# Reordering of the sync queue's shear transfers in layer 0's attention phase: start-up sequence and per-head step

A Trainium2 kernel in raw Bass, reviewed for correctness before it was run.

## The reference

~~~python
import numpy as np
import jax
import jax.numpy as jnp
def _softmax(x, axis=-1):
    return jax.nn.softmax(x, axis=axis)
def _gelu(x):
    return jax.nn.gelu(x, approximate=True)
def _silu(x):
    return jax.nn.silu(x)
def _sigmoid(x):
    return jax.nn.sigmoid(x)
def _layernorm(x, axis=-1, eps=1e-05):
    m = jnp.mean(x, axis=axis, keepdims=True)
    v = jnp.var(x, axis=axis, keepdims=True)
    return (x - m) / jnp.sqrt(v + eps)
def _scatter_add(tgt, idx, src, axis=0):
    return tgt.at[idx].add(src)
def _segment_sum(src, seg, n):
    return jax.ops.segment_sum(src, seg, n)
kernel_name = 'mk_seq_postln_d2_jaxref_r8_80314f'
def setup_inputs(seed: int=0):
    np.random.seed(seed)
    _w = jnp.asarray
    def _L0_attn_setup():
        import jax, jax.numpy as jnp
        import numpy as np
        D_MODEL = 128
        N_HEADS = 16
        D_K = D_MODEL // N_HEADS
        MAX_POS = 64
        ATT_SPAN = MAX_POS
        B, T = (4, 128)
        SCALE_FACTOR = 3
        def _heads(y):
            b, t, _ = y.shape
            return y.reshape(b, t, N_HEADS, D_K).transpose(0, 2, 1, 3)
        key = jax.random.key(seed)
        ks = jax.random.split(key, 16)
        init = lambda k, shape: jax.random.normal(k, shape, dtype=jnp.float32) * 0.02
        inp = {'x': jax.random.normal(ks[0], (B, T, D_MODEL), dtype=jnp.float32), 'Wq': init(ks[1], (D_MODEL, D_MODEL)), 'bq': jnp.zeros((D_MODEL,), jnp.float32), 'Wk': init(ks[2], (D_MODEL, D_MODEL)), 'bk': jnp.zeros((D_MODEL,), jnp.float32), 'Wv': init(ks[3], (D_MODEL, D_MODEL)), 'bv': jnp.zeros((D_MODEL,), jnp.float32), 'Wo': init(ks[4], (D_MODEL, D_MODEL)), 'bo': jnp.zeros((D_MODEL,), jnp.float32), 'Wpk': init(ks[5], (D_MODEL, D_MODEL)), 'bpk': jnp.zeros((D_MODEL,), jnp.float32), 'Wpq': init(ks[6], (D_MODEL, D_MODEL)), 'bpq': jnp.zeros((D_MODEL,), jnp.float32), 'rel_emb': init(ks[7], (2 * ATT_SPAN, D_MODEL))}
        return inp
    _L0_attn_in = _L0_attn_setup()
    def _L0_ffn_setup():
        import jax, jax.numpy as jnp
        import numpy as np
        DIM = 128
        def _reference_tuple_inner(x, W_r, W_k, W_v, mu_r, mu_k):
            B, T, C = x.shape
            x_prev = jnp.concatenate([jnp.zeros((B, 1, C), x.dtype), x[:, :-1, :]], axis=1)
            xr = mu_r * x + (1.0 - mu_r) * x_prev
            xk = mu_k * x + (1.0 - mu_k) * x_prev
            r = jax.nn.sigmoid(jnp.einsum('btc,dc->btd', xr, W_r))
            k = jnp.einsum('btc,dc->btd', xk, W_k)
            k_act = jnp.square(jax.nn.relu(k))
            out = r * jnp.einsum('btc,dc->btd', k_act, W_v)
            new_state = x[:, -1, :]
            return (out, new_state)
        key = jax.random.key(seed)
        ks = jax.random.split(key, 6)
        B, T, C = (8, 256, DIM)
        x = jax.random.normal(ks[0], (B, T, C), dtype=jnp.float32)
        s = 1.0 / np.sqrt(C)
        W_r = jax.random.uniform(ks[1], (C, C), jnp.float32, -s, s)
        W_k = jax.random.uniform(ks[2], (C, C), jnp.float32, -s, s)
        W_v = jax.random.uniform(ks[3], (C, C), jnp.float32, -s, s)
        mu_r = jax.random.uniform(ks[4], (C,), jnp.float32)
        mu_k = jax.random.uniform(ks[5], (C,), jnp.float32)
        return {'x': x, 'W_r': W_r, 'W_k': W_k, 'W_v': W_v, 'mu_r': mu_r, 'mu_k': mu_k}
    _L0_ffn_in = _L0_ffn_setup()
    def _L1_attn_setup():
        import jax, jax.numpy as jnp
        import numpy as np
        NUM_HEADS = 16
        def _sinusoid_rel_pos(seq_len, dim):
            pos = jnp.arange(seq_len - 1, -1, -1, dtype=jnp.float32)
            inv_freq = 1.0 / 10000.0 ** (jnp.arange(0, dim, 2, dtype=jnp.float32) / dim)
            ang = pos[:, None] * inv_freq[None, :]
            return jnp.concatenate([jnp.sin(ang), jnp.cos(ang)], axis=-1)
        def _rel_shift(x):
            B, H, S, L = x.shape
            x = jnp.pad(x, ((0, 0), (0, 0), (0, 0), (1, 0)))
            x = x.reshape(B, H, L + 1, S)
            return x[:, :, 1:S + 1, :]
        key = jax.random.key(seed)
        ks = jax.random.split(key, 8)
        B, S, C = (2, 256, 128)
        Dk, Dv, H = (128, 128, NUM_HEADS)
        dk = Dk // H
        scale = 0.02
        return {'x': jax.random.normal(ks[0], (B, S, C), dtype=jnp.float32), 'Wq': jax.random.normal(ks[1], (C, Dk), dtype=jnp.float32) * scale, 'Wk': jax.random.normal(ks[2], (C, Dk), dtype=jnp.float32) * scale, 'Wv': jax.random.normal(ks[3], (C, Dv), dtype=jnp.float32) * scale, 'u': jax.random.normal(ks[4], (H, dk), dtype=jnp.float32) * scale, 'v': jax.random.normal(ks[5], (H, dk), dtype=jnp.float32) * scale, 'Wo': jax.random.normal(ks[6], (Dv, C), dtype=jnp.float32) * scale, 'bo': jnp.zeros((C,), dtype=jnp.float32)}
    _L1_attn_in = _L1_attn_setup()
    def _L1_ffn_setup():
        import jax, jax.numpy as jnp
        import numpy as np
        D_IN, D_HID = (128, 512)
        def _ternary(key, shape):
            return jax.random.randint(key, shape, -1, 2).astype(jnp.float32)
        def _tlin(x, w, s):
            return jnp.einsum('bsi,oi->bso', x, w) * s
        key = jax.random.key(seed)
        ks = jax.random.split(key, 12)
        inv = lambda fan: 1.0 / np.sqrt(fan).astype(np.float32)
        return {'x': jax.random.normal(ks[0], (4, 256, D_IN), dtype=jnp.float32), 'w1_w': _ternary(ks[1], (D_HID, D_IN)), 'w1_s': jax.random.uniform(ks[2], (D_HID,), dtype=jnp.float32) * inv(D_IN), 'w2_w': _ternary(ks[3], (D_HID, D_IN)), 'w2_s': jax.random.uniform(ks[4], (D_HID,), dtype=jnp.float32) * inv(D_IN), 'h1_w': _ternary(ks[5], (D_HID, D_HID)), 'h1_s': jax.random.uniform(ks[6], (D_HID,), dtype=jnp.float32) * inv(D_HID), 'h2_w': _ternary(ks[7], (D_HID, D_HID)), 'h2_s': jax.random.uniform(ks[8], (D_HID,), dtype=jnp.float32) * inv(D_HID), 'w3_w': _ternary(ks[9], (D_IN, D_HID)), 'w3_s': jax.random.uniform(ks[10], (D_IN,), dtype=jnp.float32) * inv(D_HID)}
    _L1_ffn_in = _L1_ffn_setup()
    _d = {'L0_attn_x': _L0_attn_in['x'], 'L0_attn_Wq': _L0_attn_in['Wq'], 'L0_attn_bq': _L0_attn_in['bq'], 'L0_attn_Wk': _L0_attn_in['Wk'], 'L0_attn_bk': _L0_attn_in['bk'], 'L0_attn_Wv': _L0_attn_in['Wv'], 'L0_attn_bv': _L0_attn_in['bv'], 'L0_attn_Wo': _L0_attn_in['Wo'], 'L0_attn_bo': _L0_attn_in['bo'], 'L0_attn_Wpk': _L0_attn_in['Wpk'], 'L0_attn_bpk': _L0_attn_in['bpk'], 'L0_attn_Wpq': _L0_attn_in['Wpq'], 'L0_attn_bpq': _L0_attn_in['bpq'], 'L0_attn_rel_emb': _L0_attn_in['rel_emb'], 'L0_ffn_W_r': _L0_ffn_in['W_r'], 'L0_ffn_W_k': _L0_ffn_in['W_k'], 'L0_ffn_W_v': _L0_ffn_in['W_v'], 'L0_ffn_mu_r': _L0_ffn_in['mu_r'], 'L0_ffn_mu_k': _L0_ffn_in['mu_k'], 'L1_attn_Wq': _L1_attn_in['Wq'], 'L1_attn_Wk': _L1_attn_in['Wk'], 'L1_attn_Wv': _L1_attn_in['Wv'], 'L1_attn_u': _L1_attn_in['u'], 'L1_attn_v': _L1_attn_in['v'], 'L1_attn_Wo': _L1_attn_in['Wo'], 'L1_attn_bo': _L1_attn_in['bo'], 'L1_ffn_w1_w': _L1_ffn_in['w1_w'], 'L1_ffn_w1_s': _L1_ffn_in['w1_s'], 'L1_ffn_w2_w': _L1_ffn_in['w2_w'], 'L1_ffn_w2_s': _L1_ffn_in['w2_s'], 'L1_ffn_h1_w': _L1_ffn_in['h1_w'], 'L1_ffn_h1_s': _L1_ffn_in['h1_s'], 'L1_ffn_h2_w': _L1_ffn_in['h2_w'], 'L1_ffn_h2_s': _L1_ffn_in['h2_s'], 'L1_ffn_w3_w': _L1_ffn_in['w3_w'], 'L1_ffn_w3_s': _L1_ffn_in['w3_s']}
    _x0 = _d['L0_attn_x']
    _d['L0_attn_x'] = jax.random.normal(jax.random.fold_in(jax.random.key(seed), 1), (8, 512, 128), dtype=_x0.dtype)
    del _x0
    return _d
def reference(L0_attn_x, L0_attn_Wq, L0_attn_bq, L0_attn_Wk, L0_attn_bk, L0_attn_Wv, L0_attn_bv, L0_attn_Wo, L0_attn_bo, L0_attn_Wpk, L0_attn_bpk, L0_attn_Wpq, L0_attn_bpq, L0_attn_rel_emb, L0_ffn_W_r, L0_ffn_W_k, L0_ffn_W_v, L0_ffn_mu_r, L0_ffn_mu_k, L1_attn_Wq, L1_attn_Wk, L1_attn_Wv, L1_attn_u, L1_attn_v, L1_attn_Wo, L1_attn_bo, L1_ffn_w1_w, L1_ffn_w1_s, L1_ffn_w2_w, L1_ffn_w2_s, L1_ffn_h1_w, L1_ffn_h1_s, L1_ffn_h2_w, L1_ffn_h2_s, L1_ffn_w3_w, L1_ffn_w3_s):
    def _L0_attn_ref(x, Wq, bq, Wk, bk, Wv, bv, Wo, bo, Wpk, bpk, Wpq, bpq, rel_emb):
        import jax, jax.numpy as jnp
        import numpy as np
        D_MODEL = 128
        N_HEADS = 16
        D_K = D_MODEL // N_HEADS
        MAX_POS = 64
        ATT_SPAN = MAX_POS
        B, T = (4, 128)
        SCALE_FACTOR = 3
        def _heads(y):
            b, t, _ = y.shape
            return y.reshape(b, t, N_HEADS, D_K).transpose(0, 2, 1, 3)
        b, t, c = x.shape
        scale = 1.0 / jnp.sqrt(jnp.asarray(D_K * SCALE_FACTOR, x.dtype))
        Q = _heads(x @ Wq.T + bq)
        K = _heads(x @ Wk.T + bk)
        V = _heads(x @ Wv.T + bv)
        rel = jnp.arange(t)[None, :] - jnp.arange(t)[:, None]
        rel_pos = jnp.clip(rel + ATT_SPAN, 0, 2 * ATT_SPAN - 1)
        p2c_pos = jnp.clip(-rel + ATT_SPAN, 0, 2 * ATT_SPAN - 1)
        scores = jnp.einsum('bhqd,bhkd->bhqk', Q, K) * scale
        pos_key = (rel_emb @ Wpk.T + bpk).reshape(2 * ATT_SPAN, N_HEADS, D_K)
        c2p = jnp.einsum('bhqd,shd->bhqs', Q, pos_key) * scale
        c2p = jnp.take_along_axis(c2p, rel_pos[None, None, :, :], axis=-1)
        pos_query = (rel_emb @ Wpq.T + bpq).reshape(2 * ATT_SPAN, N_HEADS, D_K)
        p2c = jnp.einsum('bhkd,shd->bhks', K, pos_query) * scale
        p2c = jnp.take_along_axis(p2c, p2c_pos[None, None, :, :], axis=-1)
        p2c = jnp.swapaxes(p2c, -1, -2)
        scores = scores + c2p + p2c
        probs = jax.nn.softmax(scores, axis=-1)
        ctx = jnp.einsum('bhqk,bhkd->bhqd', probs, V)
        ctx = ctx.transpose(0, 2, 1, 3).reshape(b, t, c)
        return ctx @ Wo.T + bo
    def _L0_ffn_ref(x, W_r, W_k, W_v, mu_r, mu_k):
        import jax, jax.numpy as jnp
        import numpy as np
        DIM = 128
        def _reference_tuple_inner(x, W_r, W_k, W_v, mu_r, mu_k):
            B, T, C = x.shape
            x_prev = jnp.concatenate([jnp.zeros((B, 1, C), x.dtype), x[:, :-1, :]], axis=1)
            xr = mu_r * x + (1.0 - mu_r) * x_prev
            xk = mu_k * x + (1.0 - mu_k) * x_prev
            r = jax.nn.sigmoid(jnp.einsum('btc,dc->btd', xr, W_r))
            k = jnp.einsum('btc,dc->btd', xk, W_k)
            k_act = jnp.square(jax.nn.relu(k))
            out = r * jnp.einsum('btc,dc->btd', k_act, W_v)
            new_state = x[:, -1, :]
            return (out, new_state)
        return _reference_tuple_inner(x, W_r, W_k, W_v, mu_r, mu_k)[0]
    def _L1_attn_ref(x, Wq, Wk, Wv, u, v, Wo, bo):
        import jax, jax.numpy as jnp
        import numpy as np
        NUM_HEADS = 16
        def _sinusoid_rel_pos(seq_len, dim):
            pos = jnp.arange(seq_len - 1, -1, -1, dtype=jnp.float32)
            inv_freq = 1.0 / 10000.0 ** (jnp.arange(0, dim, 2, dtype=jnp.float32) / dim)
            ang = pos[:, None] * inv_freq[None, :]
            return jnp.concatenate([jnp.sin(ang), jnp.cos(ang)], axis=-1)
        def _rel_shift(x):
            B, H, S, L = x.shape
            x = jnp.pad(x, ((0, 0), (0, 0), (0, 0), (1, 0)))
            x = x.reshape(B, H, L + 1, S)
            return x[:, :, 1:S + 1, :]
        B, S, C = x.shape
        H = NUM_HEADS
        dk = Wq.shape[1] // H
        dv = Wv.shape[1] // H
        Q = (x @ Wq).reshape(B, S, H, dk).transpose(0, 2, 1, 3)
        K = (x @ Wk).reshape(B, S, H, dk).transpose(0, 2, 1, 3)
        V = (x @ Wv).reshape(B, S, H, dv).transpose(0, 2, 1, 3)
        r = _sinusoid_rel_pos(S, dk)
        term1 = jnp.einsum('bhqd,bhkd->bhqk', Q, K)
        term2 = jnp.einsum('bhqd,kd->bhqk', Q, r)
        term3 = jnp.einsum('hd,bhkd->bhk', u, K)[:, :, None, :]
        term4 = jnp.einsum('hd,kd->hk', v, r)[None, :, None, :]
        scores = (term1 + term3 + _rel_shift(term2 + term4)) / jnp.sqrt(jnp.asarray(dk, dtype=x.dtype))
        attn = jax.nn.softmax(scores, axis=-1)
        out = jnp.einsum('bhqk,bhkd->bqhd', attn, V).reshape(B, S, H * dv)
        return out @ Wo + bo
    def _L1_ffn_ref(x, w1_w, w1_s, w2_w, w2_s, h1_w, h1_s, h2_w, h2_s, w3_w, w3_s):
        import jax, jax.numpy as jnp
        import numpy as np
        D_IN, D_HID = (128, 512)
        def _ternary(key, shape):
            return jax.random.randint(key, shape, -1, 2).astype(jnp.float32)
        def _tlin(x, w, s):
            return jnp.einsum('bsi,oi->bso', x, w) * s
        h = jax.nn.silu(_tlin(x, w1_w, w1_s)) * _tlin(x, w2_w, w2_s)
        h = jax.nn.gelu(_tlin(h, h1_w, h1_s), approximate=False)
        h = jax.nn.gelu(_tlin(h, h2_w, h2_s), approximate=False)
        return _tlin(h, w3_w, w3_s)
    x = L0_attn_x
    x = _layernorm(x + _L0_attn_ref(x, L0_attn_Wq, L0_attn_bq, L0_attn_Wk, L0_attn_bk, L0_attn_Wv, L0_attn_bv, L0_attn_Wo, L0_attn_bo, L0_attn_Wpk, L0_attn_bpk, L0_attn_Wpq, L0_attn_bpq, L0_attn_rel_emb), axis=-1)
    x = _layernorm(x + _L0_ffn_ref(x, L0_ffn_W_r, L0_ffn_W_k, L0_ffn_W_v, L0_ffn_mu_r, L0_ffn_mu_k), axis=-1)
    x = _layernorm(x + _L1_attn_ref(x, L1_attn_Wq, L1_attn_Wk, L1_attn_Wv, L1_attn_u, L1_attn_v, L1_attn_Wo, L1_attn_bo), axis=-1)
    x = _layernorm(x + _L1_ffn_ref(x, L1_ffn_w1_w, L1_ffn_w1_s, L1_ffn_w2_w, L1_ffn_w2_s, L1_ffn_h1_w, L1_ffn_h1_s, L1_ffn_h2_w, L1_ffn_h2_s, L1_ffn_w3_w, L1_ffn_w3_s), axis=-1)
    return x
_drawn_inputs = setup_inputs
def setup_inputs(seed=0):
    import zlib
    import numpy as np
    out = dict(_drawn_inputs(seed))
    spreads = {'L0_attn_bq': (0.0, 0.8),
     'L0_attn_bk': (0.0, 2.0),
     'L0_attn_bv': (0.0, 0.378),
     'L0_attn_bo': (0.0, 0.1),
     'L0_attn_bpk': (0.0, 2.0),
     'L0_attn_bpq': (0.0, 0.8),
     'L1_attn_bo': (0.0, 0.1)}
    factors = {'L0_attn_Wq': 8.0,
     'L0_attn_Wk': 8.0,
     'L0_attn_Wv': 8.0,
     'L0_attn_Wpk': 8.0,
     'L0_attn_Wpq': 8.0,
     'L0_attn_rel_emb': 8.0,
     'L0_ffn_W_r': 3.216,
     'L0_ffn_mu_r': 6.376,
     'L1_attn_Wq': 8.0,
     'L1_attn_Wk': 8.0,
     'L1_attn_Wv': 8.0,
     'L1_attn_u': 8.0,
     'L1_attn_v': 8.0,
     'L1_attn_Wo': 8.0,
     'L1_ffn_w1_w': 8.0,
     'L1_ffn_w1_s': 8.0,
     'L1_ffn_w2_w': 8.0,
     'L1_ffn_w2_s': 8.0,
     'L1_ffn_h1_w': 8.0,
     'L1_ffn_h1_s': 8.0,
     'L1_ffn_h2_w': 8.0,
     'L1_ffn_h2_s': 8.0,
     'L1_ffn_w3_w': 8.0,
     'L1_ffn_w3_s': 8.0}
    for name, (base, spread) in spreads.items():
        noise = np.random.default_rng([zlib.crc32(name.encode()), seed]).standard_normal(out[name].shape)
        drawn = base * np.exp(spread * noise) if base else spread * noise
        out[name] = jnp.asarray(drawn.astype(out[name].dtype))
    for name, factor in factors.items():
        out[name] = (out[name] * factor).astype(out[name].dtype)
    return out
~~~

## The kernel before

This version passed the check below.

Parts that the change does not touch are left out, as marked.

~~~python
from contextlib import ExitStack
import concourse.bass as bass
from concourse import mybir
F32 = mybir.dt.float32
BF16 = mybir.dt.bfloat16
U32 = mybir.dt.uint32
ALU = mybir.AluOpType
ACT = mybir.ActivationFunctionType
AX = mybir.AxisListType
B, T, C = 8, 512, 128
H = 16
DH = C // H
NT = T // 128
NHEAD = B * H
SPAN = 64
REL = 2 * SPAN
HID = 512
KH = HID // 128
EPS = 1e-5
Q_PART = [0, 0, 0, 1, 1, 2]
K_PART = [0, 1, 2, 0, 1, 0]
NTERM = len(Q_PART)
TERM_RUNS = [(0, 3, 0), (3, 2, 1), (5, 1, 2)]
SR = NTERM * DH
R0 = SR + 3
R1 = 2 * SR
KHI, KLO, QLO, QHI = range(4)
GROUP = 4
NG = NHEAD // GROUP
UNROLL = {0: 8, 1: 12}
FIRST = GROUP
SCORE_AHEAD, EXP_AHEAD = 6, 4
CORR_AHEAD, KEY_AHEAD, LOAD_AHEAD = 4, 6, 7
PITCH_A = SPAN + T + SPAN
PITCH_B = 3 * REL
WIN = 2 * REL
VC = DH + 1
VW = 32
BASE = 32
SCALE = {0: (3 * DH) ** -0.5, 1: DH ** -0.5}
def build(nc, t):
    top = ExitStack()
    with top:
        sems, held = {}, ExitStack()
        def sem(name):
            if name not in sems:
                sems[name] = held.enter_context(nc.semaphore(name))
# ... lines 48 to 62 left out
        bank = [top.enter_context(nc.psum_tensor(f"bank{i}", [128, 512], F32)) for i in range(8)]
        def dram(name, shape, dt):
            return nc.dram_tensor(name, shape, dt, kind="Internal").ap()
# ... lines 66 to 73 left out
        def tables_phase():
            with ExitStack() as ctx:
                def sb(name, shape, dt=F32):
                    return ctx.enter_context(nc.sbuf_tensor(name, shape, dt))
# ... lines 78 to 211 left out
                                             part[p][:, 0:n, KHI:KLO + 1, :].rearrange("c j a t -> c j (a t)")).then_inc(p_out[p], 16)
                                same = bass.AP(part[p][:, :, :, :].tensor, (4 * q + QLO) * T, [[3 * 4 * T, C], [0, n], [1, 2 * T]])
                                sp.dma_start(dst[:, :, QLO:QHI + 1, :].rearrange("c j a t -> c j (a t)"), same).then_inc(p_out[p], 16)
                        load(0, 0)
                        for dst, src in ((wv, t["WvT"]), (wq, t["WqT"]), (wk, t["WkT"])):
                            sp.dma_start(dst[:, :], src).then_inc(w_in, 16)
                        sp.dma_start(bv[:, :], t["bv"].partition_broadcast(128)).then_inc(w_in, 16)
                        load(1, 1)
                        with sp.Fori(0, B // 2 - 1) as i:
                            for p in range(2):
                                step(i, p, True)
                        for p in range(2):
                            step(B // 2 - 1, p, False)
                        for p in range(2):
                            sp.wait_ge(p_out[p], BASE + 16 * n_out * (B // 2))
                    @block.tensor
                    def _(pe):
                        pe.wait_ge(w_in, BASE + 16 * 4)
                        with pe.Fori(0, B // 2) as i:
                            for p in range(2):
                                b = 2 * i + p
                                pe.wait_ge(x_in[p], BASE + 16 * i + 16)
                                pe.wait_ge(p_full, BASE + b - 1)
                                pe.wait_ge(p_v, BASE + b - 1)
                                for n in range(NT):
                                    last = pe.matmul(bank[3 * p + 2][:, n * 128:(n + 1) * 128], xt[p][:, n * 128:(n + 1) * 128], wv[:, :],
                                                     start=True, stop=True)
                                last.then_inc(v_ps, 1)
                                pe.matmul(bank[3 * p][:, :], wq[:, :], xt[p][:, :], start=True, stop=True).then_inc(p_ps, 1)
                                pe.matmul(bank[3 * p + 1][:, :], wk[:, :], xt[p][:, :], start=True, stop=True).then_inc(p_ps, 1)
                    @block.scalar
                    def _(act):
                        with act.Fori(0, B // 2) as i:
                            for p in range(2):
                                b = 2 * i + p
                                act.wait_ge(p_ps, BASE + 2 * b + 2)
                                act.wait_ge(p_rest, BASE + b - 1)
                                for arr, src, scale in ((QLO, 0, SCALE[0]), (QHI, 0, SCALE[0]), (KLO, 1, 1.0), (KHI, 1, 1.0)):
                                    last = nc.scalar.activation(full[p][:, arr, :], bank[3 * p + src][:, :], ACT.Identity,
                                                                bias=bias[:, arr:arr + 1], scale=scale)
                                last.then_inc(p_full, 1)
                                act.wait_ge(p_full, BASE + b + 1)
                                act.wait_ge(p_out[p], BASE + 16 * n_out * i)
                                nc.scalar.copy(part[p][:, 0, :, :], full[p][:, :, :]).then_inc(p_hi, 1)
                    @block.vector
                    def _(v):
                        for p in range(2):
                            v.memset(vt[p][:, :, :, DH:VC], 1.0).then_inc(p_vone, 1)
                        v.wait_ge(p_vone, BASE + 2)
                        v.wait_ge(w_in, BASE + 16 * 4)
                        with v.Fori(0, B // 2) as i:
                            for p in range(2):
                                b = 2 * i + p
                                v.wait_ge(v_ps, BASE + b + 1)
                                v.wait_ge(p_out[p], BASE + 16 * n_out * i)
                                for n in range(NT):
                                    last = v.tensor_tensor(vt[p][:, :, n, 0:DH],
                                                           bank[3 * p + 2][:, n * 128:(n + 1) * 128].rearrange("p (h d) -> p h d", d=DH),
                                                           bv[:, :].rearrange("p (h d) -> p h d", d=DH), ALU.add)
                                last.then_inc(p_v, 1)
                                v.wait_ge(p_hi, BASE + b + 1)
                                v.tensor_tensor(left[p][:, :, :], full[p][:, :, :], part[p][:, 0, :, :], ALU.subtract).then_inc(p_rest, 1)
                                v.wait_ge(p_rest, BASE + b + 1)
                                v.tensor_copy(part[p][:, 1, :, :], left[p][:, :, :]).then_inc(p_mid, 1)
                                v.wait_ge(p_mid, BASE + b + 1)
                                v.tensor_tensor(part[p][:, 2, :, :], left[p][:, :, :], part[p][:, 1, :, :], ALU.subtract).then_inc(p_lo, 1)
        def attention_phase(layer):
            rel = layer == 0
            unroll = UNROLL[layer]
            loops = (NHEAD - FIRST - LOAD_AHEAD) // unroll
            last = NHEAD - FIRST - unroll * loops
            vslots = unroll // GROUP
            with ExitStack() as ctx:
                def sb(name, shape, dt=F32):
                    return ctx.enter_context(nc.sbuf_tensor(f"a{layer}_{name}", shape, dt))
                def s(name):
                    return sem(f"a{layer}_{name}")
                rows = R0 if rel else R1
                stks = sb("stks", [rows, unroll, 4, T], BF16)
                stk = [stks[:, i] for i in range(unroll)]
                vs = [sb(f"vs{i}", [128, GROUP * NT * VC + VW - VC]) for i in range(vslots)]
                prob = [sb(f"prob{i}", [128, NT, T]) for i in range(2)]
                probt = [sb(f"probt{i}", [128, NT, T]) for i in range(unroll)]
                negmax = [sb(f"negmax{i}", [128, NT]) for i in range(2)]
                ident = sb("ident", [128, 128])
                mask = sb("mask", [128, 128], U32)
                outs = sb("outs", [128, T])
                if rel:
                    tabs = sb("tabs", [R0, unroll, 2 * REL], BF16)
                    tab = [tabs[:, i] for i in range(unroll)]
                    keyside = [sb(f"keyside{i}", [128, T]) for i in range(2)]
                    sheared = [sb(f"sheared{i}", [128, T]) for i in range(4)]
                    corr = [sb(f"corr{i}", [128, NT, REL]) for i in range(2)]
                    band = [sb(f"band{i}", [128, NT, WIN]) for i in range(2)]
                score_banks = bank[0:4] if rel else bank[0:3]
                others = bank[4:5] if rel else bank[3:5]
                cbank = bank[7]
                turned_bank = [bank[5], bank[6], bank[6], bank[5]] if rel else [bank[5], bank[6]] * 2
                key_bank, corr_bank = bank[5], bank[6]
                s_const, s_pad, held_off = s("const"), s("pad"), s("held_off")
                stk_in = [s(f"stk_in{i}") for i in range(unroll)]
                v_in = [s(f"v_in{i}") for i in range(vslots)]
                score_mm, fixed, mid_fixed, added, maxed, exped = (s(n) for n in ("score_mm", "fixed", "mid_fixed", "added", "maxed", "exped"))
                turned, copied, pv_mm, out_copied, out_written = (s(n) for n in ("turned", "copied", "pv_mm", "out_copied", "out_written"))
                if rel:
                    key_mm, key_copied, a_written, corr_mm, corr_copied, b_written = (
                        s(n) for n in ("key_mm", "key_copied", "a_written", "corr_mm", "corr_copied", "b_written"))
                    sheared_in = [s(f"sheared_in{i}") for i in range(4)]
                    band_in = [s(f"band_in{i}") for i in range(2)]
                    tab_in, consts_in = ([s(f"{n}_in{i}") for i in range(unroll // GROUP)] for n in ("tab", "consts"))
                poskey_in = s("poskey_in")
                class Head:
                    def __init__(self, i, at):
                        self.i, self.slot = i + at // unroll, at % unroll
                        self.n = unroll * i + at
                    def use(self, ring):
                        return (unroll // ring) * self.i + self.slot // ring
                def tile_banks(h, n):
                    at = NT * h.slot + n
                    return score_banks[at % len(score_banks)], others[at % len(others)]
                def made(n):
                    return min(n, NHEAD) if isinstance(n, int) else n
                def cut(n):
                    return min(T, 128 * n + (REL + SPAN if rel else 128))
                def fix_cols(n):
                    a = 128 * n + (SPAN if rel else 0)
                    return a, min(T, a + 128)
                def mid_cols(n):
                    return 128 * n + 1, min(T, 128 * n + 129)
                def win_cols(n):
                    a, e = 128 * n - SPAN, 128 * n - SPAN + WIN
                    return max(a, 0), min(e, T), max(a, 0) - a
                def hold(q, event, value):
                    q.wait_ge(event, BASE + value)
                    q.sem_inc(held_off, 1)
                per_stk = 16 if rel else 48
                def head_load(sp, h):
                    j, b = h.slot, h.n // H
                    own = bass.ts(h.n % H, DH)
                    if rel:
                        sp.dma_start(stk[j][0:SR, :, :], stack[0][b, :, own, :, :]).then_inc(stk_in[j], 16)
                    else:
                        sp.dma_start(stk[j][0:SR, KLO:QLO + 1, :], stack[1][b, :, own, 0:2, :]).then_inc(stk_in[j], 16)
                        sp.dma_start(stk[j][0:SR, QHI, :], stack[1][b, :, own, 1, :]).then_inc(stk_in[j], 16)
                        sp.dma_start(stk[j][SR:R1, QLO:QHI + 1, :], stack[1][b, :, own, 2:4, :]).then_inc(stk_in[j], 16)
                def tab_load(sp, h):
                    src = table[bass.ds(h.n % H, GROUP)].rearrange("h r c -> r h c")
                    sp.dma_start(tabs[:, h.slot:h.slot + GROUP, :], src).then_inc(tab_in[h.slot // GROUP], 16)
                def consts_load(sp, h):
                    src = consts[bass.ds(h.n % H, GROUP), :, QHI, :].rearrange("h r t -> r h t")
                    sp.dma_start(stks[SR:R0, h.slot:h.slot + GROUP, QHI, :], src).then_inc(consts_in[h.slot // GROUP], 16)
                def shear_a_write(sp, h):
                    hold(sp, key_copied, h.n + 1)
                    sp.dma_start(shear_a[h.slot % 4, :, SPAN:SPAN + T], keyside[h.slot % 2][:, :]).then_inc(a_written, 16)
                def shear_a_read(sp, h):
                    hold(sp, a_written, 16 * (h.n + 1))
                    skew = bass.AP(shear_a.tensor, (h.slot % 4) * 128 * PITCH_A, [[PITCH_A + 1, 128], [1, T]])
                    sp.dma_start(sheared[h.slot % 4][:, :], skew).then_inc(sheared_in[h.slot % 4], 16)
                def shear_b_write(sp, h):
                    hold(sp, corr_copied, h.n + 1)
                    dst = shear_b[h.slot % 4].rearrange("(n p) c -> p n c", p=128)[:, :, REL:2 * REL]
                    sp.dma_start(dst, corr[h.slot % 2][:, :, :]).then_inc(b_written, 16)
                def shear_b_read(sp, h):
                    hold(sp, b_written, 16 * (h.n + 1))
                    skew = bass.AP(shear_b.tensor, (h.slot % 4) * T * PITCH_B + REL,
                                   [[PITCH_B - 1, 128], [128 * PITCH_B, NT], [1, WIN]])
                    sp.dma_start(band[h.slot % 2][:, :, :], skew).then_inc(band_in[h.slot % 2], 16)
                def group_store(sp, h, more):
                    g = h.use(GROUP)
                    hold(sp, out_copied, g + 1)
                    sp.dma_start(heads_out[bass.ts(g, GROUP)], outs[:, :]).then_inc(out_written, 16)
                    if more:
                        sp.dma_start(vs[h.slot // GROUP][:, 0:GROUP * NT * VC], values[g + vslots]).then_inc(v_in[h.slot // GROUP], 16)
                def sync_step(sp, i, j, left, weighed=True):
                    n = unroll * i + j
                    if rel and left > 1:
                        hold(sp, added, 4 * (n + 1))
                        shear_b_read(sp, Head(i, j + 2))
                    if rel and left > 2:
                        shear_b_write(sp, Head(i, j + 3))
                    if rel and left > CORR_AHEAD:
                        shear_a_write(sp, Head(i, j + CORR_AHEAD + 1))
                    if left > LOAD_AHEAD - 1:
                        hold(sp, maxed, 4 * n)
                        head_load(sp, Head(i, j + LOAD_AHEAD))
                    if rel and j % GROUP == 1 and left >= 10:
                        tab_load(sp, Head(i, j + 7))
                    if rel and j % GROUP == GROUP - 1 and left >= 8:
                        hold(sp, maxed, 4 * (n + 1))
                        consts_load(sp, Head(i, j + 5))
                    if rel and left > CORR_AHEAD:
                        shear_a_read(sp, Head(i, j + CORR_AHEAD + 1))
                    if weighed and j % GROUP == GROUP - 1:
                        group_store(sp, Head(i, j + 1 - 2 * GROUP), left >= GROUP * (vslots - 1))
                start_phase()
                with nc.Block() as block:
                    @block.sync
                    def _(sp):
                        if rel:
                            head_load(sp, Head(0, 0))
                            for g in range(unroll // GROUP):
                                tab_load(sp, Head(0, GROUP * g))
                            for g in range(unroll // GROUP):
                                own = slice(GROUP * g, GROUP * g + GROUP)
                                sp.dma_start(stks[SR:R0, own, :, :].rearrange("r h a t -> r h (a t)"),
                                             consts[own].rearrange("h r a t -> r h (a t)")).then_inc(consts_in[g], 16)
                        for g in range(vslots):
                            sp.dma_start(vs[g][:, 0:GROUP * NT * VC], values[g]).then_inc(v_in[g], 16)
                        sp.dma_start(ident[:, :], t["ident"]).then_inc(s_const, 16)
                        sp.dma_start(mask[:, :], t[f"mask{layer}"]).then_inc(s_const, 16)
                        if not rel:
                            every = bass.AP(t["poskey"].tensor, 0, [[T, SR], [0, unroll], [1, T]])
                            sp.dma_start(stks[SR:R1, :, KLO, :], every).then_inc(poskey_in, 16)
                        for j in range(1 if rel else 0, LOAD_AHEAD):
                            head_load(sp, Head(0, j))
                        if rel:
                            for j in range(4):
                                shear_a_write(sp, Head(0, j))
                                shear_a_read(sp, Head(0, j))
                            shear_b_write(sp, Head(0, 0))
                            shear_a_write(sp, Head(0, 4))
                            shear_a_read(sp, Head(0, 4))
                            shear_b_read(sp, Head(0, 0))
                            shear_b_write(sp, Head(0, 1))
                            shear_b_read(sp, Head(0, 1))
                            shear_b_write(sp, Head(0, 2))
                        for j in range(FIRST):
                            sync_step(sp, 0, j, NHEAD, weighed=False)
                        with sp.Fori(0, loops) as i:
                            for j in range(unroll):
                                sync_step(sp, i, FIRST + j, NHEAD)
                        for j in range(last):
                            sync_step(sp, loops, FIRST + j, last - 1 - j)
                        group_store(sp, Head(loops, FIRST + last - GROUP), False)
                        sp.wait_ge(out_written, BASE + 16 * NG)
                    def score_tile(pe, h, n):
                        tile, k = 4 * h.n + n, stk[h.slot]
                        score, other = tile_banks(h, n)
                        q = slice(128 * n, 128 * n + 128)
                        c = cut(n)
                        if n == 0:
                            pe.wait_ge(stk_in[h.slot], BASE + per_stk * (h.i + 1))
                            if rel:
                                pe.wait_ge(consts_in[h.slot // GROUP], BASE + 16 * (h.i + 1))
                        pe.wait_ge(exped, BASE + tile - len(score_banks) + 1)
                        lo = SR if rel else R1
                        pe.matmul(score[:, 0:c], k[0:lo, QLO, q], k[0:lo, KLO, 0:c], start=True, stop=True)
                        khi = KHI if rel else KLO
                        if c < T:
                            pe.matmul(score[:, c:T], k[:, QHI, q], k[:, khi, c:T], start=True, stop=True)
                        pe.wait_ge(fixed if rel else mid_fixed, BASE + tile - len(others) + 1)
                        a, e = fix_cols(n)
                        last = pe.matmul(other[:, 0:e - a], k[:, QHI, q], k[:, khi, a:e], start=True, stop=True)
                        if not rel:
                            a, e = mid_cols(n)
                            last = pe.matmul(other[:, 128:128 + e - a], k[0:SR, QLO, q], k[0:SR, KLO, a:e],
                                             start=True, stop=True)
                        last.then_inc(score_mm, 1)
                    def turn(pe, h, k):
                        if k == 0:
                            pe.wait_ge(exped, BASE + 4 * h.n + 4)
                        if rel and k == 1:
                            pe.wait_ge(corr_copied, BASE + made(h.n + CORR_AHEAD))
                        elif rel and k == 3:
                            pe.wait_ge(key_copied, BASE + made(h.n + KEY_AHEAD + 1))
                        else:
                            pe.wait_ge(copied, BASE + 4 * h.n + (k if rel else k - 1))
                        for n in range(NT):
                            last = pe.transpose(turned_bank[k][:, n * 128:(n + 1) * 128],
                                                prob[h.slot % 2][:, n, k * 128:(k + 1) * 128], ident[:, :])
                        last.then_inc(turned, 1)
                    def weigh(pe, h, k):
                        g = h.slot // GROUP
                        if k == 0:
                            pe.wait_ge(v_in[g], BASE + 16 * (h.i + 1))
                            pe.wait_ge(out_copied, BASE + h.use(GROUP))
                            pe.wait_ge(copied, BASE + 4 * (h.n + GROUP))
                        for j in range(GROUP):
                            at = VC * (NT * j + k)
                            pe.matmul(cbank[32 * j:32 * j + VW, :], vs[g][:, at:at + VW], probt[h.slot + j][:, k, :],
                                      start=(k == 0), stop=(k == NT - 1)).then_inc(pv_mm, 1)
                    def key_side(pe, h):
                        pe.wait_ge(stk_in[h.slot], BASE + per_stk * (h.i + 1))
                        pe.wait_ge(tab_in[h.slot // GROUP], BASE + 16 * (h.i + 1))
                        pe.matmul(key_bank[:, :], tab[h.slot][:, 0:REL], stk[h.slot][:, KLO, :], start=True, stop=True).then_inc(key_mm, 1)
                    def correction(pe, h):
                        pe.wait_ge(sheared_in[h.slot % 4], BASE + 16 * (h.use(4) + 1))
                        for n in range(NT):
                            q = slice(128 * n, 128 * n + 128)
                            pe.matmul(corr_bank[:, q], sheared[h.slot % 4][:, q], ident[:, :], is_transpose=True, start=True, stop=False)
                            last = pe.matmul(corr_bank[:, q], stk[h.slot][0:SR, QLO, q], tab[h.slot][0:SR, REL:2 * REL], start=False, stop=True)
                        last.then_inc(corr_mm, 1)
                    def ahead(i, j, k, tiles):
                        return Head(i, j + (k + tiles) // NT), (k + tiles) % NT
                    def tensor_step(pe, i, j, left, weighed=True):
                        own = Head(i, j)
                        for k in range(NT):
                            if left >= (k + SCORE_AHEAD) // NT:
                                score_tile(pe, *ahead(i, j, k, SCORE_AHEAD))
                            turn(pe, own, k)
                            if k == 0 and weighed:
                                weigh(pe, Head(i, j - j % GROUP - GROUP), j % GROUP)
                            if rel and k == 1 and left >= KEY_AHEAD:
                                pe.wait_ge(copied, BASE + 4 * own.n + 1)
                                key_side(pe, Head(i, j + KEY_AHEAD))
                        if rel and left >= CORR_AHEAD:
                            pe.wait_ge(copied, BASE + 4 * own.n + 3)
                            correction(pe, Head(i, j + CORR_AHEAD))
                    @block.tensor
                    def _(pe):
                        pe.wait_ge(s_const, BASE + 32)
                        if not rel:
                            pe.wait_ge(poskey_in, BASE + 16)
                        if rel:
                            for g in range(unroll // GROUP):
                                pe.wait_ge(consts_in[g], BASE + 16)
                            for j in range(KEY_AHEAD):
                                pe.wait_ge(key_copied, BASE + j)
                                key_side(pe, Head(0, j))
                            for j in range(CORR_AHEAD):
                                pe.wait_ge(corr_copied, BASE + j)
                                correction(pe, Head(0, j))
                            pe.wait_ge(key_copied, BASE + KEY_AHEAD)
                        for n in range(SCORE_AHEAD):
                            score_tile(pe, *ahead(0, 0, 0, n))
                        pe.wait_ge(s_pad, BASE + vslots)
                        for j in range(FIRST):
                            tensor_step(pe, 0, j, NHEAD, weighed=False)
                        with pe.Fori(0, loops) as i:
                            for j in range(unroll):
                                tensor_step(pe, i, FIRST + j, NHEAD)
                        for j in range(last):
                            tensor_step(pe, loops, FIRST + j, last - 1 - j)
                        for k in range(NT):
                            weigh(pe, Head(loops, FIRST + last - GROUP), k)
                    def mix(v, h, n):
                        score, other = tile_banks(h, n)
                        v.wait_ge(score_mm, BASE + 4 * h.n + n + 1)
                        a, e = fix_cols(n)
                        v.sem_inc(held_off, 1)
                        v.copy_predicated(score[:, a:e], mask[:, 0:e - a], other[:, 0:e - a]).then_inc(fixed, 1)
                    def finish(v, h, n):
                        score, other = tile_banks(h, n)
                        v.wait_ge(fixed, BASE + 4 * h.n + n + 1)
                        if rel:
                            if n == 0:
                                v.wait_ge(band_in[h.slot % 2], BASE + 16 * (h.use(2) + 1))
                            a, e, w = win_cols(n)
                            v.tensor_tensor(score[:, a:e], score[:, a:e], band[h.slot % 2][:, n, w:w + e - a], ALU.add).then_inc(added, 1)
                        else:
                            a, e = mid_cols(n)
                            v.sem_inc(held_off, 1)
                            v.copy_predicated(score[:, a:e], ident[:, 0:e - a].bitcast(U32),
                                              other[:, 128:128 + e - a]).then_inc(mid_fixed, 1)
                    def row_max(v, h, n):
                        score, other = tile_banks(h, n)
                        v.wait_ge(added if rel else mid_fixed, BASE + 4 * h.n + n + 1)
                        if n == 0:
                            v.wait_ge(exped, BASE + 4 * (h.n - 1))
                        v.tensor_reduce(negmax[h.slot % 2][:, n:n + 1], score[:, :], AX.X, ALU.max, negate=True).then_inc(maxed, 1)
                    def key_out(v, h):
                        v.wait_ge(key_mm, BASE + h.n + 1)
                        v.wait_ge(a_written, BASE + 16 * (h.n - 1))
                        v.tensor_copy(keyside[h.slot % 2][:, :], key_bank[:, :]).then_inc(key_copied, 1)
                    @block.vector
                    def _(v):
                        for g in range(vslots):
                            v.memset(vs[g][:, GROUP * NT * VC:], 0.0).then_inc(s_pad, 1)
                        v.wait_ge(s_const, BASE + 32)
                        if rel:
                            for j in range(KEY_AHEAD):
                                key_out(v, Head(0, j))
                        for n in range(SCORE_AHEAD):
                            mix(v, *ahead(0, 0, 0, n))
                            if n:
                                row_max(v, *ahead(0, 0, 0, n - 1))
                            finish(v, *ahead(0, 0, 0, n))
                        def vector_step(i, j, left):
                            for k in range(NT):
                                if left >= (k + SCORE_AHEAD) // NT:
                                    mix(v, *ahead(i, j, k, SCORE_AHEAD))
                                if left >= (k + SCORE_AHEAD - 1) // NT:
                                    row_max(v, *ahead(i, j, k, SCORE_AHEAD - 1))
                                if left >= (k + SCORE_AHEAD) // NT:
                                    finish(v, *ahead(i, j, k, SCORE_AHEAD))
                                if rel and k == 1 and left >= KEY_AHEAD:
                                    key_out(v, Head(i, j + KEY_AHEAD))
                        for j in range(FIRST):
                            vector_step(0, j, NHEAD)
                        with v.Fori(0, loops) as i:
                            for j in range(unroll):
                                vector_step(i, FIRST + j, NHEAD)
                        for j in range(last):
                            vector_step(loops, FIRST + j, last - 1 - j)
                    def exp_tile(act, h, n):
                        act.wait_ge(maxed, BASE + 4 * h.n + n + 1)
                        if n == 0:
                            act.wait_ge(turned, BASE + 4 * (h.n - 1))
                        score, _ = tile_banks(h, n)
                        nc.scalar.activation(prob[h.slot % 2][:, n, :], score[:, :], ACT.Exp,
                                             bias=negmax[h.slot % 2][:, n:n + 1]).then_inc(exped, 1)
# ... lines 613 to 626 left out
                    def _(act):
                        if rel:
                            for j in range(CORR_AHEAD):
                                corr_out(act, Head(0, j))
                        for n in range(EXP_AHEAD):
                            exp_tile(act, *ahead(0, 0, 0, n))
                        def scalar_step(i, j, left, weighed=True):
                            own = Head(i, j)
                            for k in range(NT):
                                if left >= (k + EXP_AHEAD) // NT:
                                    exp_tile(act, *ahead(i, j, k, EXP_AHEAD))
                                copy_turned(act, own, k)
                                if k == 1 and weighed and j % GROUP == GROUP - 1:
                                    group_out(act, Head(i, j - j % GROUP - GROUP))
                            if rel and left >= CORR_AHEAD:
                                corr_out(act, Head(i, j + CORR_AHEAD))
                        for j in range(FIRST):
                            scalar_step(0, j, NHEAD, weighed=False)
# ... lines 645 to 650 left out
        def dense_phase(layer):
            first = layer == 0
            with ExitStack() as ctx:
                def sb(name, shape, dt=F32):
                    return ctx.enter_context(nc.sbuf_tensor(f"d{layer}_{name}", shape, dt))
# ... lines 656 to 658 left out
                N_FIRST = 3
# ... lines 660 to 751 left out
                with nc.Block() as block:
# ... lines 753 to 804 left out
                    def _(pe):
# ... lines 806 to 846 left out
                        def step(b, more, load):
# ... lines 848 to 857 left out
                            for m in range(KH):
                                hidden(b, m, bank[m], h1, ha, e["ha"], e["h1_mm"])
                                if more and m == 1:
                                    out_product(b + 1)
                            if more:
                                flip1(b + 1)
                            for m in range(KH):
                                if more and m == 2:
                                    pe.wait_ge(e["summed"], BASE + b + 2)
                                if more and m == 3:
                                    pe.wait_ge(e["xt1"], BASE + b + 2)
                                hidden(b, m, h2_banks[m], h2, hb, e["hb"], e["h2_mm"])
# ... lines 870 to 884 left out
                    def _(p):
                        p.memset(half[:, :], -0.5).then_inc(ready, 1)
                        p.wait_ge(ready, BASE + 1)
                        def step(b, more, load):
                            if more:
# ... lines 890 to 892 left out
                                else:
                                    norm_pool(p, b + 1, 1)
                            if not more and not first:
                                norm_pool(p, b, 2)
                            if first:
# ... lines 898 to 1083 left out
def _tables(np):
# ... lines 1085 to 1100 left out
    return {
        "ident": np.eye(128, dtype=np.float32), "mask0": (c >= p).astype(np.uint32), "mask1": (c >= p + 2).astype(np.uint32),
        "negblock": block, "trig": np.ascontiguousarray(np.tile(trig, (H, 1, 1)).astype(np.float32)),
        "poskey": np.concatenate([bits[i] for i in K_PART]),
    }
def kernel(**inputs):
# ... lines 1107 to 1135 left out
    for n, v in arrays.items():
        dt = BF16 if n == "poskey" else mybir.dt.from_np(v.dtype)
        if n == "poskey":
            t[n] = nc.dram_tensor("in_" + n, v.shape, mybir.dt.uint16, kind="ExternalInput").ap().bitcast(BF16)
        else:
            t[n] = nc.dram_tensor("in_" + n, v.shape, dt, kind="ExternalInput").ap()
    t["out"] = nc.dram_tensor("out_0", (B, T, C), F32, kind="ExternalOutput").ap()
# ... lines 1143 to 1146 left out
~~~

## The change

The change interleaves the two DRAM skew round trips (the key-side "shear_a" one and the correction "shear_b" one) on the sync queue. At start-up each head's `shear_b_write` and `shear_b_read` go out as soon as that head's correction can exist, instead of after all of the first heads' `shear_a` traffic. In the steady step `shear_a_write` moves ahead of the hold on `added`, so that the key-side write no longer stands behind that hold. Waits, buffers and the other engines' programs stay as they were.

~~~diff
--- before.py
+++ after.py
@@ -383,15 +383,15 @@
                     if more:
                         sp.dma_start(vs[h.slot // GROUP][:, 0:GROUP * NT * VC], values[g + vslots]).then_inc(v_in[h.slot // GROUP], 16)
                 def sync_step(sp, i, j, left, weighed=True):
                     n = unroll * i + j
+                    if rel and left > CORR_AHEAD:
+                        shear_a_write(sp, Head(i, j + CORR_AHEAD + 1))
                     if rel and left > 1:
                         hold(sp, added, 4 * (n + 1))
                         shear_b_read(sp, Head(i, j + 2))
                     if rel and left > 2:
                         shear_b_write(sp, Head(i, j + 3))
-                    if rel and left > CORR_AHEAD:
-                        shear_a_write(sp, Head(i, j + CORR_AHEAD + 1))
                     if left > LOAD_AHEAD - 1:
                         hold(sp, maxed, 4 * n)
                         head_load(sp, Head(i, j + LOAD_AHEAD))
                     if rel and j % GROUP == 1 and left >= 10:
@@ -424,18 +424,23 @@
                             sp.dma_start(stks[SR:R1, :, KLO, :], every).then_inc(poskey_in, 16)
                         for j in range(1 if rel else 0, LOAD_AHEAD):
                             head_load(sp, Head(0, j))
                         if rel:
-                            for j in range(4):
-                                shear_a_write(sp, Head(0, j))
-                                shear_a_read(sp, Head(0, j))
+                            shear_a_write(sp, Head(0, 0))
+                            shear_a_read(sp, Head(0, 0))
+                            shear_a_write(sp, Head(0, 1))
                             shear_b_write(sp, Head(0, 0))
+                            shear_a_read(sp, Head(0, 1))
+                            shear_a_write(sp, Head(0, 2))
+                            shear_b_read(sp, Head(0, 0))
+                            shear_b_write(sp, Head(0, 1))
+                            shear_a_read(sp, Head(0, 2))
+                            shear_a_write(sp, Head(0, 3))
+                            shear_b_read(sp, Head(0, 1))
+                            shear_b_write(sp, Head(0, 2))
+                            shear_a_read(sp, Head(0, 3))
                             shear_a_write(sp, Head(0, 4))
                             shear_a_read(sp, Head(0, 4))
-                            shear_b_read(sp, Head(0, 0))
-                            shear_b_write(sp, Head(0, 1))
-                            shear_b_read(sp, Head(0, 1))
-                            shear_b_write(sp, Head(0, 2))
                         for j in range(FIRST):
                             sync_step(sp, 0, j, NHEAD, weighed=False)
                         with sp.Fori(0, loops) as i:
                             for j in range(unroll):
~~~

## The check

The check is the build for the chip, then a run in the instruction-level simulator with its race detector on. The run must end, and the outputs must be finite and agree with the reference within bounds. The ways it can end:

A. it passes
B. a data race: two accesses to the same memory (SBUF, PSUM or DRAM) that nothing orders, a PSUM bank conflict among them
C. a semaphore race: a wait that different increments can meet, or an increment or clear that is not ordered with a wait and can change what the wait sees
D. deadlock or hang: instructions wait on each other for ever, whether the build finds the cycle, the simulator stops, or the run times out
E. NaN or inf turns up in an output or on the way
F. wrong values: finite, but they differ from the reference by more than the check allows
G. a read of memory that was never written or still holds another tile's data, or an access out of bounds
H. the build refuses the kernel: no space, an operand or instruction that the hardware rules do not allow, or a check of the builder such as low-precision accumulation
I. the chip stops the program with an error

## The review, before the run

Only the order of the sync queue's instructions changes. `hold` is a `q.wait_ge` followed by a `q.sem_inc` on `held_off`, so whatever stands behind an unmet hold is not issued. The question is whether every hold can be met by work that does not depend on a later entry of the same queue.

**Start-up, layer 0 (least trusted).** The new order begins a_write 0, a_read 0, a_write 1, b_write 0, a_read 1, a_write 2. All semaphore values below are relative to `BASE`.

- a_write 0 and a_write 1 need `key_copied` at 1 and 2. `key_out` for heads 0 and 1 waits for `a_written` at -16 and 0, so both pass. a_read 0 needs `a_written` at 16, which a_write 0 supplies.
- b_write 0 does `hold(sp, corr_copied, h.n + 1)`, so it needs `corr_copied` at 1. That needs `corr_out` of head 0 on the scalar engine, and so `correction(pe, Head(0, 0))`. The body of `corr_out` is left out, but it can only copy what that matmul made.
- The tensor engine runs its whole key loop before any correction: `for j in range(KEY_AHEAD): pe.wait_ge(key_copied, BASE + j); key_side(...)`, with `KEY_AHEAD` = 6. `key_side` of head 5 waits for `key_copied` at 5, so `key_out` of head 4 must finish first.
- `key_out` has `v.wait_ge(a_written, BASE + 16 * (h.n - 1))`, because `keyside` has two slots. Head 2 needs 16 and head 3 needs 32, which a_writes 0 and 1 give. Head 4 needs 48, which needs a_write 2.
- a_write 2 stands behind b_write 0 on the sync queue.

The cycle is closed. Sync waits for `corr_copied` = 1. The tensor engine waits at `key_side(5)` for `key_copied` = 5 and has reached only 4. Vector waits in `key_out(4)` for `a_written` = 48 and has only 32. Scalar waits in its first `corr_out`. No other instruction shown raises `a_written`, and the reads raise `sheared_in` instead.

In the old order a_writes 0 to 3 preceded b_write 0, so `a_written` reached 64. That covers even head 5's `key_out`. The diff leaves the tensor and vector start-up loops unchanged, so nothing breaks the cycle.

**Steady step.** `shear_a_write` of head n+5 needs `key_copied` at n+6.
- Vector makes that in step n-1 after k = 1, when it has finished tiles only up to head n. The band of head n was read in sync step n-2.
- That `key_out` needs `a_written` at 16·(n+4), covered by a_write n+3 in sync step n-2.

Moving the write ahead of the `added` hold therefore makes no cycle by itself.

**Reuse of buffers.**
- `shear_a[h.slot % 4]`: the write of head n+5 overwrites head n+1's region. For n of 1 and more, `key_side(n+5)` comes after `correction(n+1)` on the tensor engine, and that correction waited for `sheared_in`; for n = 0, the write of head 5 stands behind b_write 1 on the sync queue, whose hold implies correction 1. Safe.
- At start-up, a_write 4 over head 0's region is still behind b_write 0, whose hold implies correction 0. a_read 4 into `sheared[0]` is ordered the same way. Safe if reached.
- `keyside` slots are guarded by `a_written`.
- `shear_b_read` keeps its `added` hold before refilling a `band` slot, and each a_read still follows its a_write's completion.

**Counts and the rest.** Each head's four transfers are still issued once, with the same increments. Shapes, access patterns, dtypes, PSUM banks and numerics are untouched. Layer 1 skips every `rel` branch. The tables phase before this one is unchanged. The queue stalls before any newly ordered access could race.

Chances: A 2%, B 1%, C 1%, D 95%, E 0%, F 0%, G 1%, H 0%, I 0%.

Forecast: D

## The result

The version deadlocked.

~~~text
DeadlockException: Deadlock detected!
simulate(): machine quiescent with 6 timeline(s) still parked — deadlock:
  core 0 I-1436: parked on SemWait { wait: SyncWait { sync_type: semaphore, id: 151, ant_name: Some("a0_key_copied"), wait_mode: sem_ge_imm, wait_value: Some(37), wait_reg: None }, receive_overhead_ns: 12 }
  core 0 I-3142: parked on SemWait { wait: SyncWait { sync_type: semaphore, id: 152, ant_name: Some("a0_a_written"), wait_mode: sem_ge_imm, wait_value: Some(80), wait_reg: None }, receive_overhead_ns: 7 }
  core 0 I-3144: parked on DeviceAcquire { device: Engine { engine: DVE, component: WAIT_STAGE }, role: OTHER, parts: DeviceParts { mask: 65535, mode: 0 } }
  core 0 I-4134: parked on SemWait { wait: SyncWait { sync_type: semaphore, id: 153, ant_name: Some("a0_corr_mm"), wait_mode: sem_ge_imm, wait_value: Some(33), wait_reg: None }, receive_overhead_ns: 4 }
  core 0 I-4881: parked on SemWait { wait: SyncWait { sync_type: semaphore, id: 96, ant_name: Some("barrier_Pool_Activation_PE_DVE_SP_gather"), wait_mode: sem_ge_imm, wait_value: Some(4), wait_reg: None }, receive_overhead_ns: 8 }
  core 0 I-694: parked on SemWait { wait: SyncWait { sync_type: semaphore, id: 154, ant_name: Some("a0_corr_copied"), wait_mode: sem_ge_imm, wait_value: Some(33), wait_reg: None }, receive_overhead_ns: 0 }
  Core 0: DVE waits for SP, SP waits for ACT, ACT waits for PE, PE waits for DVE.
  The program has branches, so an instruction said to be still to come may never run.
  Core 0: DVE is stuck at I-3142 (TensorCopy, kernel.py:580): a0_a_written (Sem152) is 64 and must be >= 80. SP I-701 (DMACopy, kernel.py:365) would add 16, but comes 5 instructions after I-694, where SP is stuck; 21 more instructions would add to it.
  Core 0: SP is stuck at I-694 (EventSemaphore, just before kernel.py:373): a0_corr_copied (Sem154) is 32 and must be >= 33. ACT I-4135 (TensorCopy, kernel.py:630) would add 1, but comes 1 instruction after I-4134, where ACT is stuck; 23 more instructions would add to it.
  Core 0: ACT is stuck at I-4134 (EventSemaphore, just before kernel.py:630): a0_corr_mm (Sem153) is 32 and must be >= 33. PE I-1447 (Matmult, kernel.py:507) would add 1, but comes 10 instructions after I-1436, where PE is stuck; 23 more instructions would add to it.
  Core 0: PE is stuck at I-1436 (EventSemaphore, just before kernel.py:501): a0_key_copied (Sem151) is 36 and must be >= 37. DVE I-3142 (TensorCopy, kernel.py:580) would add 1, but DVE is stuck at it; 19 more instructions would add to it.
[cut]
~~~

## The repair

A later version passed the same check. Against the failing version:

~~~diff
--- before.py
+++ after.py
@@ -383,30 +383,30 @@
                     if more:
                         sp.dma_start(vs[h.slot // GROUP][:, 0:GROUP * NT * VC], values[g + vslots]).then_inc(v_in[h.slot // GROUP], 16)
                 def sync_step(sp, i, j, left, weighed=True):
                     n = unroll * i + j
                     if rel and left > CORR_AHEAD:
                         shear_a_write(sp, Head(i, j + CORR_AHEAD + 1))
                     if rel and left > 1:
                         hold(sp, added, 4 * (n + 1))
                         shear_b_read(sp, Head(i, j + 2))
-                    if rel and left > 2:
-                        shear_b_write(sp, Head(i, j + 3))
                     if left > LOAD_AHEAD - 1:
                         hold(sp, maxed, 4 * n)
                         head_load(sp, Head(i, j + LOAD_AHEAD))
                     if rel and j % GROUP == 1 and left >= 10:
                         tab_load(sp, Head(i, j + 7))
                     if rel and j % GROUP == GROUP - 1 and left >= 8:
                         hold(sp, maxed, 4 * (n + 1))
                         consts_load(sp, Head(i, j + 5))
                     if rel and left > CORR_AHEAD:
                         shear_a_read(sp, Head(i, j + CORR_AHEAD + 1))
+                    if rel and left > 2:
+                        shear_b_write(sp, Head(i, j + 3))
                     if weighed and j % GROUP == GROUP - 1:
                         group_store(sp, Head(i, j + 1 - 2 * GROUP), left >= GROUP * (vslots - 1))
                 start_phase()
                 with nc.Block() as block:
                     @block.sync
                     def _(sp):
                         if rel:
                             head_load(sp, Head(0, 0))
                             for g in range(unroll // GROUP):
@@ -419,33 +419,28 @@
                             sp.dma_start(vs[g][:, 0:GROUP * NT * VC], values[g]).then_inc(v_in[g], 16)
                         sp.dma_start(ident[:, :], t["ident"]).then_inc(s_const, 16)
                         sp.dma_start(mask[:, :], t[f"mask{layer}"]).then_inc(s_const, 16)
                         if not rel:
                             every = bass.AP(t["poskey"].tensor, 0, [[T, SR], [0, unroll], [1, T]])
                             sp.dma_start(stks[SR:R1, :, KLO, :], every).then_inc(poskey_in, 16)
                         for j in range(1 if rel else 0, LOAD_AHEAD):
                             head_load(sp, Head(0, j))
                         if rel:
-                            shear_a_write(sp, Head(0, 0))
-                            shear_a_read(sp, Head(0, 0))
-                            shear_a_write(sp, Head(0, 1))
+                            for j in range(4):
+                                shear_a_write(sp, Head(0, j))
+                                shear_a_read(sp, Head(0, j))
                             shear_b_write(sp, Head(0, 0))
-                            shear_a_read(sp, Head(0, 1))
-                            shear_a_write(sp, Head(0, 2))
+                            shear_a_write(sp, Head(0, 4))
+                            shear_a_read(sp, Head(0, 4))
                             shear_b_read(sp, Head(0, 0))
                             shear_b_write(sp, Head(0, 1))
-                            shear_a_read(sp, Head(0, 2))
-                            shear_a_write(sp, Head(0, 3))
                             shear_b_read(sp, Head(0, 1))
                             shear_b_write(sp, Head(0, 2))
-                            shear_a_read(sp, Head(0, 3))
-                            shear_a_write(sp, Head(0, 4))
-                            shear_a_read(sp, Head(0, 4))
                         for j in range(FIRST):
                             sync_step(sp, 0, j, NHEAD, weighed=False)
                         with sp.Fori(0, loops) as i:
                             for j in range(unroll):
                                 sync_step(sp, i, FIRST + j, NHEAD)
                         for j in range(last):
                             sync_step(sp, loops, FIRST + j, last - 1 - j)
                         group_store(sp, Head(loops, FIRST + last - GROUP), False)
                         sp.wait_ge(out_written, BASE + 16 * NG)
~~~

## Which parts matter

Each of these was run through the same check:

- only the part of the repair at lines 392 to 393 (from `if rel and left > 2:`) of the failing version: deadlocked, as before
- only the part of the repair at lines 404 to 404 (from `if weighed and j % GROUP == GROUP - 1:`) of the failing version: deadlocked, as before
- only the part of the repair at lines 428 to 442 (from `shear_a_write(sp, Head(0, 0))`) of the failing version: passed the check

## Why

The fault is in layer 0's start-up sequence on the sync queue. After the change it runs `shear_a_write(sp, Head(0, 0))`, `shear_a_read(sp, Head(0, 0))`, `shear_a_write(sp, Head(0, 1))`, then `shear_b_write(sp, Head(0, 0))`. The third key-side write, `shear_a_write(sp, Head(0, 2))`, now stands after that `shear_b_write`.

First the code order on each engine.
- Sync: `shear_b_write` of head 0, then `shear_a_read` of head 1, then `shear_a_write` of head 2.
- Tensor: the whole loop `for j in range(KEY_AHEAD)` of `key_side`, heads 0 to 5, then the loop of `correction`.
- Vector: `key_out` of heads 0 to 5, in order.
- Scalar: `corr_out` of head 0 before its other work.

Now the waits, with `BASE` = 32.
- Sync, in `shear_b_write` of head 0, needs `corr_copied` at 33. The message says "a0_corr_copied (Sem154) is 32 and must be >= 33".
- Scalar would raise it in `corr_out`, but is parked on `a0_corr_mm`, 32 against 33. That increment is on the last matmul of `correction` of head 0.
- Tensor has not reached `correction`. It is parked before `key_side` of head 5, on `pe.wait_ge(key_copied, BASE + j)` with j = 5: "is 36 and must be >= 37".
- Vector would raise `key_copied` to 37 in `key_out` of head 4. It first waits at `v.wait_ge(a_written, BASE + 16 * (h.n - 1))`, which is 32 + 48 = 80: "is 64 and must be >= 80".

The value 64 is 32 plus two completed writes, those of heads 0 and 1. The next increment comes from head 2's write, which stands behind the stalled hold. The tool closes the same ring: "DVE waits for SP, SP waits for ACT, ACT waits for PE, PE waits for DVE."

The root is that `keyside` has two slots. The tensor engine wants five keys copied before its first correction, so three key-side writes must be issued before the first wait that needs a correction. The old order issued four.

The part of the repair at lines 428 to 442 puts back `for j in range(4)` with a write and a read each, ahead of `shear_b_write` of head 0. `a_written` can then reach 32 + 64 = 96, enough for `key_out` of heads 4 and 5. This part alone passed the check. It cures the cycle, since it makes the needed increments available before the wait.

The other two parts are the two ends of one move of `shear_b_write` inside `sync_step`. Each alone still deadlocked, and the stall lies before any `sync_step` runs, so they have nothing to do with this fault. The passing part left the change's earlier `shear_a_write` in `sync_step` in place, so that move is not the fault either.

A smaller repair would move only `shear_a_read(sp, Head(0, 1))` and then `shear_a_write(sp, Head(0, 2))` ahead of `shear_b_write(sp, Head(0, 0))`. By the counts above this breaks the ring (not run). The evidence does not settle whether moving `shear_b_write` later in `sync_step` gains any time. The body of `corr_out` is left out above, so its waits beyond `corr_mm` are not known.

## On a chip

On a chip this program would hang too: four in-order instruction streams wait on semaphores that only the others can raise, and nothing in the cycle depends on simulated timing. This rests on the kernel's code and on the Trainium skill, page "Debugging Trainium Hangs", which names unsatisfiable semaphore waits as a usual cause of a hang.

## The review in hindsight

The review was right on both the letter and the cause. The deciding step was placing the sync queue's order beside the other engines' start-up loops: "The tensor engine runs its whole key loop before any correction". It then counted `a_written`: "Head 4 needs 48, which needs a_write 2", and saw that "a_write 2 stands behind b_write 0 on the sync queue".

Its relative values 1, 5 and 48 are the message's 33, 37 and 80 once `BASE` is added, and its 32 for `a_written` is the message's 64. All four engines were named in the positions where the tool found them.

It also held that moving the write ahead of the `added` hold in the steady step "makes no cycle by itself". The run with only the start-up part repaired kept that move and passed. That paragraph followed the vector and sync queues but did not trace the tensor engine's own waits before `key_side`, so its conclusion was less closely argued than the start-up part. No error came of it.

## What to carry to other kernels

When transfers on one in-order queue are reordered, list for each wait every increment it needs through the other engines, and check that none of those increments comes later on the same queue. Pay most attention to start-up code, where one engine may run a whole look-ahead loop before the work that the moved wait needs. With a ring of r slots and a consumer that wants n > r items produced before it goes on, the queue that issues the releases must issue at least n - r of them ahead of any wait of its own for what the consumer does after that point; here that was 5 - 2 = 3, and only two were.
